# A change to a kernel

A Trainium2 kernel in Tile for eight cores. Each change is traced through the code before it is run; then its result is given, and at the end why.

## The inputs

From the reference program:

~~~python
kernel_name = 'mk_flamingo_gated_d1_seqx_r4_b92c81'
~~~

The reference program's inputs, by name, type and shape, before any split over the cores:

~~~text
x: bfloat16 [2, 1024, 256]
ctx_1024: bfloat16 [2, 77, 256]
g_xattn: bfloat16 [1]
g_ffn: bfloat16 [1]
L0_xattn_ln_gamma: bfloat16 [256]
L0_xattn_ln_beta: bfloat16 [256]
L0_xattn_w_q: bfloat16 [256, 1024]
L0_xattn_w_kv: bfloat16 [256, 2048]
L0_xattn_w_out: bfloat16 [1024, 256]
L0_xattn_b_out: bfloat16 [256]
L0_xattn_gate: bfloat16 [1]
L0_ffn_clip_x: bfloat16 [1]
L0_ffn_clip_down: bfloat16 [1]
L0_ffn_w_gate: bfloat16 [704, 256]
L0_ffn_w_up: bfloat16 [704, 256]
L0_ffn_w_down: bfloat16 [256, 704]
~~~

## The kernel

This version passes the check below.

~~~python
from concourse import mybir, bass
from concourse.libnrt import (
    PhysicalAddress,
    get_dma_mask_from_physical,
    logical_to_physical_core_id,
)
F32 = mybir.dt.float32
BF = mybir.dt.bfloat16
I16 = mybir.dt.int16
I8 = mybir.dt.int8
ALU = mybir.AluOpType
AF = mybir.ActivationFunctionType
X = mybir.AxisListType.X
EPS = 1e-5
ALL = ("core_a", "core_b", "hbm")
def input_shard_spec():
    return {
        "x": ("core_a", ("core_b", "hbm"), None),
        "ctx_1024": ("core_a", None, None),
        "L0_ffn_w_gate": (ALL, None),
        "L0_ffn_w_up": (ALL, None),
        "L0_ffn_w_down": (ALL, None),
    }
def kernel(tc, ins, outs):
    nc = tc.nc
    out = outs[0]
    V, S, G, T = nc.vector, nc.scalar, nc.gpsimd, nc.tensor
    groups = [list(range(8))]
    with (
        tc.sbuf_pool(name="sb", bufs=1) as sb,
        tc.psum_pool(name="ps", bufs=1) as ps,
        tc.manual_schedule(),
    ):
        def st(shape, dt, name):
            return sb.tile(shape, dt, name=name)
        def pt(bank, name, shape=[128, 512], dt=F32):
            return ps.tile(shape, dt, name=name, offset=bank * 2048)
        xt = st([128, 2, 256], BF, "xt")
        ctx = st([77, 256], BF, "ctxt")
        wk = [st([128, 2, 512], BF, f"wk{h}") for h in range(2)]
        wq = [st([128, 2, 512], BF, f"wq{h}") for h in range(2)]
        wv = [st([128, 2, 512], BF, f"wv{h}") for h in range(2)]
        wo = st([128, 8, 256], BF, "wo")
        bo = st([128, 256], BF, "bo")
        bo1 = st([128, 256], BF, "bo1")
        avg = st([128, 128], BF, "avg")
        gb = st([128, 2, 2], BF, "gb")
        scl = st([128, 5], BF, "scl")
        gun = st([88, 2, 256], BF, "gun")
        dn = st([32, 704], BF, "dn")
        idf = st([128, 128], F32, "idf")
        idb = st([128, 128], BF, "idb")
        wrm = st([128, 256], BF, "wrm")
        GU = st([128, 4, 704], BF, "GU")
        WD = st([128, 6, 256], BF, "WD")
        gus = st([128, 4, 88], BF, "gus")
        wds = st([128, 6, 32], BF, "wds")
        ev1 = st([128, 8], F32, "ev1")
        ev2 = st([128, 8], F32, "ev2")
        full0 = st([128, 8, 256], BF, "full0")
        full = [full0[:], wo[:]]
        nmx = [st([128, 2, 128], BF, f"nmx{g}") for g in range(4)]
        Va = [st([77, 8, 65], BF, f"Va{n}") for n in range(2)]
        mhalf = st([128, 2], F32, "mhalf")
        mone = st([128, 2], F32, "mone")
        tiny = st([128, 2], F32, "tiny")
        wps = [pt(1, "wps0", [128, 256])]
        def warm(n):
            for _ in range(n):
                T.matmul(wps[-1][:], lhsT=wrm[:, 0:128], rhs=wrm[:], start=True, stop=True)
        w_q = ins["L0_xattn_w_q"][:, :].rearrange("(c p) n -> p c n", p=128)
        w_kv = ins["L0_xattn_w_kv"][:, :].rearrange("(c p) n -> p c n", p=128)
        nc.sync.dma_start(out=xt[:], in_=ins["x"][0].rearrange("(p t) d -> p t d", t=2))
        nc.scalar.dma_start(out=ctx[:], in_=ins["ctx_1024"][0])
        for k, nm in enumerate(("ln_gamma", "ln_beta")):
            nc.scalar.dma_start(out=gb[:, k], in_=ins["L0_xattn_" + nm][:].rearrange("(c p) -> p c", p=128))
        for dst, src in ((wk[0], w_kv[:, :, 0:512]), (wv[0], w_kv[:, :, 1024:1536]), (wq[0], w_q[:, :, 0:512]),
                         (wk[1], w_kv[:, :, 512:1024]), (wq[1], w_q[:, :, 512:1024]), (wv[1], w_kv[:, :, 1536:2048])):
            nc.sync.dma_start(out=dst[:], in_=src)
        for k, nm in enumerate(("g_xattn", "L0_xattn_gate", "g_ffn", "L0_ffn_clip_x", "L0_ffn_clip_down")):
            nc.sync.dma_start(out=scl[:, k:k + 1], in_=ins[nm][:].partition_broadcast(128))
        nc.sync.dma_start(out=bo[:], in_=ins["L0_xattn_b_out"][:].partition_broadcast(128))
        nc.sync.dma_start(out=wo[:], in_=ins["L0_xattn_w_out"][:, :].rearrange("(c p) n -> p c n", p=128))
        V.memset(wrm[:], 1.0)
        V.memset(tiny[:], 0.0)
        G.memset(avg[:], 1.0 / 128.0)
        V.memset(mhalf[:], -0.5)
        V.memset(mone[:], -1.0)
        G.memset(idb[:], 0.0)
        G.affine_select(out=idb[:], in_=idb[:], compare_op=ALU.not_equal, fill=1.0, base=0,
                        pattern=[[-1, 128]], channel_multiplier=1)
        nc.gpsimd.dma_start(out=dn[:], in_=ins["L0_ffn_w_down"][:, :])
        for n in range(2):
            G.memset(Va[n][:, :, 64:65], 1.0)
        G.tensor_copy(idf[:], idb[:])
        for g in range(4):
            V.memset(nmx[g][:], 0.0)
        V.memset(full0[:], 0.0)
        S.activation(tiny[:, 1:2], tiny[:, 0:1], AF.Exp)
        warm(11)
        cp = pt(6, "cp", [128, 2, 80], BF)
        for c in range(2):
            T.transpose(cp[:, c, 0:77], ctx[:, c * 128:(c + 1) * 128], idb[0:77, 0:77])
        warm(4)
        cT = st([128, 2, 77], BF, "cT")
        sta = [st([128, 6], F32, f"sta{t}") for t in range(2)]
        mv = [st([128, 2], F32, f"mv{t}") for t in range(2)]
        ve = [st([128, 1], F32, f"ve{t}") for t in range(2)]
        rs = [st([128, 1], F32, f"rs{t}") for t in range(2)]
        xn = [st([128, 256], BF, f"xn{t}") for t in range(2)]
        V.bn_stats(sta[0][:], xt[:, 0])
        V.bn_aggr(mv[0][:], sta[0][:])
        V.bn_stats(sta[1][:], xt[:, 1])
        V.tensor_scalar(ve[0][:], mv[0][:, 1:2], 1.0 + EPS, EPS * EPS, op0=ALU.mult, op1=ALU.add)
        V.bn_aggr(mv[1][:], sta[1][:])
        V.tensor_scalar(ve[1][:], mv[1][:, 1:2], 1.0 + EPS, EPS * EPS, op0=ALU.mult, op1=ALU.add)
        V.tensor_copy(cT[:], cp[:, :, 0:77])
        for t in range(2):
            G.tensor_tensor(rs[t][:], ve[t][:], mhalf[:, 0:1], op=ALU.pow)
        nc.gpsimd.dma_start(out=gun[:, 0], in_=ins["L0_ffn_w_gate"][:, :])
        nc.gpsimd.dma_start(out=gun[:, 1], in_=ins["L0_ffn_w_up"][:, :])
        kT = [st([128, 4, 77], BF, f"kT{g}") for g in range(2)]
        def k_half(g):
            kp = pt(g, f"kp{g}")
            for j in range(4):
                for c in range(2):
                    T.matmul(kp[:, j * 77:(j + 1) * 77], lhsT=wk[g][:, c, j * 128:(j + 1) * 128],
                             rhs=cT[:, c], start=(c == 0), stop=(c == 1))
            return kp
        def k_ev(g, kp):
            S.activation(kT[g][:].rearrange("p j k -> p (j k)"), kp[:, 0:308], AF.Copy, scale=0.125)
        k_ev(0, k_half(0))
        gbf = st([128, 2, 2], F32, "gbf")
        xp = [pt(2 + c, f"xp{c}", [128, 256], BF) for c in range(2)]
        am_w = st([88, 2], F32, "am_w")
        sw = st([88, 2], F32, "sw")
        iw = st([88, 2], F32, "iw")
        am_d = [st([32, 1], F32, f"am_d{k}") for k in range(2)]
        sd = st([32, 1], F32, "sd")
        id_ = st([32, 1], F32, "id_")
        V.tensor_scalar(xn[0][:], xt[:, 0], mv[0][:, 0:1], rs[0][:, 0:1], op0=ALU.subtract, op1=ALU.mult)
        V.tensor_scalar(xn[1][:], xt[:, 1], mv[1][:, 0:1], rs[1][:, 0:1], op0=ALU.subtract, op1=ALU.mult)
        V.tensor_copy(gbf[:], gb[:])
        V.tensor_reduce(am_d[0][:], dn[:, 0:352], axis=X, op=ALU.max, apply_absolute_value=True)
        warm(2)
        for t in range(2):
            for c in range(2):
                T.transpose(xp[c][:, t * 128:(t + 1) * 128], xn[t][:, c * 128:(c + 1) * 128], idb[:])
        Vp = [pt(7 - n, f"vp{n}") for n in range(1)]
        def v_mm(n, c, lo, hi, start, stop):
            T.matmul(Vp[n][0:77, lo:hi], lhsT=cT[:, c], rhs=wv[n][:, c, lo:hi], start=start, stop=stop)
        for c in range(2):
            v_mm(0, c, 0, 512, c == 0, c == 1)
        xT = [st([128, 256], BF, f"xT{c}") for c in range(2)]
        V.tensor_scalar(xT[0][:], xp[0][:], gbf[:, 0, 0:1], gbf[:, 1, 0:1], op0=ALU.mult, op1=ALU.add)
        S.activation(xT[1][:], xp[1][:], AF.Identity, scale=gbf[:, 0, 1:2], bias=gbf[:, 1, 1:2])
        V.tensor_copy(Va[0][:, :, 0:64], Vp[0][0:77, :].rearrange("p (h d) -> p h d", d=64))
        qT = [st([128, 2, 256], BF, f"qT{q}") for q in range(4)]
        nmT = [st([128, 256], BF, f"nmT{g}") for g in range(4)]
        q0 = [st([128, 256], BF, f"q0{jj}") for jj in range(2)]
        def qv(u, jj):
            return q0[jj] if u == 0 else qT[u][:, jj]
        eT = [st([77, 2, 2, 256], BF, f"eT{u}") for u in range(4)]
        def q_mm(dst, q, jjs):
            for c in range(2):
                for n, jj in enumerate(jjs):
                    j = (q % 2) * 2 + jj
                    T.matmul(dst[:, n * 256:(n + 1) * 256], lhsT=wq[q // 2][:, c, j * 128:(j + 1) * 128], rhs=xT[c][:],
                             start=(c == 0 and n == 0), stop=(c == 1 and n == len(jjs) - 1))
        def q_unit(q, bank):
            qp = pt(bank, f"qp{q}")
            q_mm(qp, q, (0, 1))
            S.copy(qT[q][:].rearrange("p j k -> p (j k)"), qp[:])
        def s_mm(u, bank):
            sp = pt(bank, f"sp{u}", [128, 2, 512])
            for t in range(2):
                for jj in range(2):
                    for par in range(2):
                        lo, hi = par * 64, par * 64 + 64
                        o = (t * 2 + jj) * 77
                        T.matmul(sp[:, par, o:o + 77], lhsT=qv(u, jj)[lo:hi, t * 128:(t + 1) * 128],
                                 rhs=kT[u // 2][lo:hi, (u % 2) * 2 + jj], start=True, stop=True)
            return sp
        def s_max(u, sp):
            V.tensor_reduce(nmx[u][:].rearrange("p t (b q) -> p b t q", b=2)[:, :, :, 0:2],
                            sp[:, :, 0:308].rearrange("p b (t j k) -> p b t j k", t=2, k=77), axis=X, op=ALU.max, negate=True)
        def nm_mm(n, bank):
            np_ = pt(bank, f"np{n}", [128, 256], BF)
            for t in range(2):
                T.transpose(np_[:, t * 128:(t + 1) * 128], nmx[n][:, t], idb[:])
            return np_
        def e_scores(u, bank):
            sp = pt(bank, f"ep{u}", [128, 2, 512])
            for jj in range(2):
                for par in range(2):
                    lo, hi = par * 64, par * 64 + 64
                    T.matmul(sp[0:77, par, jj * 256:(jj + 1) * 256], lhsT=kT[u // 2][lo:hi, (u % 2) * 2 + jj],
                             rhs=qv(u, jj)[lo:hi, :], start=(jj == 0), stop=False)
            return sp
        def e_exp(u, sp):
            for jj in range(2):
                for par in range(2):
                    lo, hi = par * 64, par * 64 + 64
                    r = lo + jj
                    T.matmul(sp[0:77, par, jj * 256:(jj + 1) * 256], lhsT=idb[lo:hi, r:r + 1].to_broadcast([64, 77]),
                             rhs=nmT[u][lo:hi, :], start=False, stop=(jj == 1))
        def e_act(u, sp):
            S.activation(eT[u][:].rearrange("p b j s -> p b (j s)"), sp[0:77], AF.Exp)
        th = st([128, 3], F32, "th")
        c1 = st([128, 1], F32, "c1")
        sg = st([128, 2], F32, "sg")
        for jj in range(2):
            qp = pt(4 + jj, f"qp0{jj}", [128, 256])
            q_mm(qp, 0, (jj,))
            (V.tensor_copy if jj else S.copy)(q0[jj][:], qp[:])
        guq = [st([88, 256], I8, f"guq{k}") for k in range(2)]
        gud = [st([88, 256], BF, f"gud{k}") for k in range(2)]
        ids = [st([128, 128], F32, f"ids{k}") for k in range(2)]
        dnq = st([32, 704], I8, "dnq")
        dnd = st([32, 704], BF, "dnd")
        q_unit(1, 6)
        k_ev(1, k_half(1))
        V.tensor_reduce(am_d[1][:], dn[:, 352:704], axis=X, op=ALU.max, apply_absolute_value=True)
        G.tensor_scalar(sd[:], am_d[0][:], am_d[1][:, 0:1], 1.0 / 127.0, op0=ALU.max, op1=ALU.mult)
        G.tensor_tensor(id_[:], sd[:], mone[0:32, 0:1], op=ALU.pow)
        G.tensor_scalar(dnq[:], dn[:], id_[:, 0:1], None, op0=ALU.mult)
        sp0 = s_mm(0, 2)
        s_max(0, sp0)
        q_unit(2, 0)
        sp1 = s_mm(1, 4)
        s_max(1, sp1)
        q_unit(3, 6)
        S.activation(th[:], scl[:, 0:3], AF.Tanh)
        S.activation(sg[:], scl[:, 3:5], AF.Exp, scale=-1.0)
        G.tensor_tensor(c1[:], th[:, 0:1], th[:, 1:2], op=ALU.mult)
        G.tensor_scalar(bo1[:], bo[:], c1[:, 0:1], None, op0=ALU.mult)
        np0 = nm_mm(0, 7)
        V.tensor_copy(nmT[0][:], np0[:])
        sp2 = s_mm(2, 2)
        s_max(2, sp2)
        ep0 = e_scores(0, 0)
        np1 = nm_mm(1, 6)
        V.tensor_copy(nmT[1][:], np1[:])
        e_exp(0, ep0)
        e_act(0, ep0)
        sp3 = s_mm(3, 4)
        s_max(3, sp3)
        ep1 = e_scores(1, 2)
        e_exp(1, ep1)
        e_act(1, ep1)
        np2 = nm_mm(2, 7)
        V.tensor_copy(nmT[2][:], np2[:])
        V.tensor_reduce(am_w[:], gun[:], axis=X, op=ALU.max, apply_absolute_value=True)
        Vp.append(pt(6, "vp1"))
        for c in range(2):
            v_mm(1, c, 0, 256, c == 0, False)
        np3 = nm_mm(3, 0)
        V.tensor_copy(nmT[3][:], np3[:])
        V.tensor_scalar(sw[:], am_w[:], 1.0 / 127.0, None, op0=ALU.mult)
        ep2 = e_scores(2, 4)
        e_exp(2, ep2)
        e_act(2, ep2)
        for c in range(2):
            v_mm(1, c, 256, 512, False, c == 1)
        V.tensor_scalar(Va[1][:, :, 0:64], Vp[1][0:77, :].rearrange("p (h d) -> p h d", d=64), c1[0:77, 0:1], None, op0=ALU.mult)
        V.reciprocal(iw[:], sw[:])
        for k in range(2):
            G.tensor_scalar(guq[k][:], gun[:, k], iw[:, k:k + 1], None, op0=ALU.mult)
            G.tensor_scalar(gud[k][:], guq[k][:], sw[:, k:k + 1], None, op0=ALU.mult)
        G.tensor_scalar(dnd[:], dnq[:], sd[:, 0:1], None, op0=ALU.mult)
        osb = [st([128, 2, 4, 64], BF, f"osb{u}") for u in range(4)]
        oT = [st([128, 2, 2, 128], BF, f"oT{u}") for u in range(3)]
        oT3 = [st([128, 2, 128], BF, f"oT3{t}") for t in range(2)]
        def av(u, bank):
            op = pt(bank, f"av{u}", [128, 2, 512])
            for t in range(2):
                for h in range(4):
                    T.matmul(op[:, t, h * 65:(h + 1) * 65], lhsT=eT[u][:, h % 2, h // 2, t * 128:(t + 1) * 128],
                             rhs=Va[u // 2][:, (u % 2) * 4 + h], start=True, stop=True)
            return op[:, :, 0:260].rearrange("p t (h e) -> p t h e", e=65)
        def av_ev(u, ov):
            rec = st([128, 2, 4], F32, f"rec{u}")
            V.reciprocal(rec[:], ov[:, :, :, 64])
            V.tensor_tensor(osb[u][:], ov[:, :, :, 0:64],
                            rec[:].unsqueeze(3).to_broadcast([128, 2, 4, 64]), op=ALU.mult)
        def o_t(u, bank):
            tp = pt(bank, f"tp{u}", [128, 2, 2, 128], BF)
            for t in range(2):
                for jj in range(2):
                    T.transpose(tp[:, t, jj], osb[u][:, t, 2 * jj:2 * jj + 2].rearrange("p h d -> p (h d)"), idb[:])
            return tp
        def o_ev(u, tp):
            if u < 2:
                S.activation(oT[u][:], tp[:], AF.Copy, scale=c1[:, 0:1])
            elif u == 2:
                S.copy(oT[u][:], tp[:])
            else:
                for t in range(2):
                    S.copy(oT3[t][:], tp[:, t])
        def proj(u, t):
            for jj in range(2):
                T.matmul(yp[t][:, 0:256], lhsT=oT3[t][:, jj] if u == 3 else oT[u][:, t, jj], rhs=wo[:, 2 * u + jj],
                         start=False, stop=(u == 3 and jj == 1))
        def gu_t():
            gp = pt(1, "gp", [128, 4, 88], BF)
            for k in range(2):
                for c in range(2):
                    T.transpose(gp[:, 2 * k + c], gud[k][:, c * 128:(c + 1) * 128], idb[0:88, 0:88])
            V.tensor_copy(gus[:], gp[:])
        av_ev(0, av(0, 0))
        ep3 = e_scores(3, 2)
        e_exp(3, ep3)
        e_act(3, ep3)
        av_ev(1, av(1, 6))
        tp0 = o_t(0, 4)
        o_ev(0, tp0)
        ov2 = av(2, 0)
        ov3 = av(3, 2)
        av_ev(2, ov2)
        tp1 = o_t(1, 5)
        o_ev(1, tp1)
        yp = [pt(6 + t, f"yp{t}") for t in range(2)]
        for t in range(2):
            T.matmul(yp[t][:, 0:256], lhsT=idb[:], rhs=xt[:, t], start=True, stop=False)
        for t in range(2):
            T.matmul(yp[t][:, 0:256], lhsT=avg[:], rhs=bo1[:], start=False, stop=False)
        av_ev(3, ov3)
        o_ev(2, o_t(2, 0))
        for t in range(2):
            proj(0, t)
        wps.append(pt(5, "wps1", [128, 256]))
        o_ev(3, o_t(3, 4))
        V.tensor_scalar(sg[:], sg[:], 1.0, 127.0, op0=ALU.add, op1=ALU.mult)
        V.reciprocal(sg[:], sg[:])
        for k in range(2):
            V.tensor_scalar(ids[k][:], idf[:], sg[:, k:k + 1], None, op0=ALU.mult)
        for u in (1, 2):
            for t in range(2):
                proj(u, t)
        gu_t()
        for t in range(2):
            proj(3, t)
        warm(14)
        coll = tc.collective(replica_groups=groups, shared_outs=[GU[:], WD[:], ev1[:], ev2[:], full[0], full[1]], sems=6)
        cc = coll.__enter__()
        i0 = cc.remote_dma_broadcast_einops(GU[:], gus[:], remote_sem=cc.sems[0], repeat="R p a j -> S p a (R j)")
        S.activation(tiny[:, 1:2], tiny[:, 0:1], AF.Silu)
        stb = [st([128, 6], F32, f"stb{t}") for t in range(2)]
        mv2 = st([128, 2, 2], F32, "mvb")
        ve2 = st([128, 2], F32, "veb")
        rs2 = st([128, 2], F32, "rsb")
        nrs = st([128, 1], F32, "nrs")
        xc = [st([128, 256], F32, f"xc{t}") for t in range(2)]
        xn2 = [st([128, 256], F32, f"xnb{t}") for t in range(2)]
        ax = [st([128, 1], F32, f"ax{t}") for t in range(2)]
        x2 = [st([128, 256], F32, f"x2{t}") for t in range(2)]
        am1 = st([128, 1], F32, "am1")
        am1m = st([128, 1], F32, "am1m")
        for t in range(2):
            V.bn_stats(stb[t][:], yp[t][:, 0:256])
        for t in range(2):
            V.bn_aggr(mv2[:, t], stb[t][:])
        G.tensor_scalar(ve2[:], mv2[:, :, 1], EPS, None, op0=ALU.add)
        G.tensor_tensor(rs2[:], ve2[:], mhalf[:], op=ALU.pow)
        S.activation(xc[1][:], yp[1][:, 0:256], AF.Identity, scale=-1.0, bias=mv2[:, 1, 0:1])
        V.tensor_scalar(xc[0][:], yp[0][:, 0:256], mv2[:, 0, 0:1], None, op0=ALU.subtract)
        V.tensor_reduce(ax[0][:], xc[0][:], axis=X, op=ALU.max, apply_absolute_value=True)
        S.activation(xn2[0][:], xc[0][:], AF.Copy, scale=rs2[:, 0:1])
        G.tensor_tensor(am1[:], ax[0][:], rs2[:, 0:1], op=ALU.mult)
        V.tensor_reduce(ax[1][:], xc[1][:], axis=X, op=ALU.max, apply_absolute_value=True)
        G.tensor_scalar(nrs[:], rs2[:, 1:2], -1.0, None, op0=ALU.mult)
        S.activation(xn2[1][:], xc[1][:], AF.Copy, scale=nrs[:, 0:1])
        V.scalar_tensor_tensor(am1m[:], ax[1][:], rs2[:, 1:2], am1[:], op0=ALU.mult, op1=ALU.max)
        x2p = [pt(c, f"x2p{c}") for c in range(2)]
        ap1 = pt(2, "ap1", [128, 128], F32)
        T.matmul(ap1[:], lhsT=am1m[:].to_broadcast([128, 128]), rhs=ids[0][:], start=True, stop=True)
        for t in range(2):
            for c in range(2):
                T.transpose(x2p[c][:, t * 128:(t + 1) * 128], xn2[t][:, c * 128:(c + 1) * 128], idf[:])
        x2T = [st([128, 256], F32, f"x2T{c}") for c in range(2)]
        for c in range(2):
            S.copy(x2T[c][:], x2p[c][:, 0:256])
        for t in range(2):
            S.copy(x2[t][:], yp[t][:, 0:256])
        sm1 = st([128, 1], F32, "sm1")
        V.tensor_reduce(sm1[:], ap1[:], axis=X, op=ALU.max)
        i2 = cc.remote_dma_broadcast_einops(ev1[:], sm1[:], remote_sem=cc.sems[2], repeat="R p f -> S p (R f)")
        dp = pt(3, "dp", [128, 6, 32], BF)
        for c in range(5):
            T.transpose(dp[:, c], dnd[:, c * 128:(c + 1) * 128], idb[0:32, 0:32])
        for b in range(2):
            T.transpose(dp[b * 64:(b + 1) * 64, 5], dnd[:, 640:704], idb[0:32, 0:32])
        S.copy(wds[:], dp[:])
        i1 = cc.remote_dma_broadcast_einops(WD[:], wds[:], remote_sem=cc.sems[1], repeat="R p a j -> S p a (R j)")
        cc.wait_inc(cc.sems[2], i2, acquire=[ev1[:]])
        sx = st([128, 1], F32, "sx")
        isx = st([128, 1], F32, "isx")
        V.tensor_reduce(sx[:], ev1[:], axis=X, op=ALU.max)
        V.reciprocal(isx[:], sx[:])
        cc.wait_inc(cc.sems[0], i0, acquire=[GU[:]])
        xqi = [st([128, 256], I16, f"xqi{c}") for c in range(2)]
        xq = [st([128, 256], BF, f"xq{c}") for c in range(2)]
        S.activation(xqi[1][:], x2T[1][:], AF.Copy, scale=isx[:, 0:1])
        V.tensor_scalar(xqi[0][:], x2T[0][:], isx[:, 0:1], 127.0, op0=ALU.mult, op1=ALU.min)
        V.tensor_scalar(xq[0][:], xqi[0][:], -128.0, None, op0=ALU.max)
        V.tensor_scalar(xq[1][:], xqi[1][:], 127.0, -128.0, op0=ALU.min, op1=ALU.max)
        sl = [st([128, 256], F32, f"sl{k}") for k in range(6)]
        hA = st([128, 4, 256], F32, "hA")
        hB = st([128, 2, 256], F32, "hB")
        amx = st([128, 6], F32, "amx")
        uc = [st([128, 256], F32, f"uc{i}") for i in range(2)]
        am2m = st([128, 1], F32, "am2m")
        ht = {0: hA[:, 0], 2: hA[:, 1], 4: hA[:, 2], 1: hB[:, 0], 3: hB[:, 1], 5: hA[:, 3, 0:128]}
        warm(10)
        def gate_up(dst, w, i):
            for c in range(2):
                if i < 5:
                    T.matmul(dst, lhsT=GU[:, 2 * w + c, i * 128:(i + 1) * 128], rhs=xq[c][:], start=(c == 0), stop=(c == 1))
                else:
                    for t in range(2):
                        T.matmul(dst[t * 64:(t + 1) * 64, :], lhsT=GU[:, 2 * w + c, 640:704],
                                 rhs=xq[c][:, t * 128:(t + 1) * 128], start=(c == 0), stop=(c == 1))
        def h_mul(i, up):
            V.tensor_tensor(ht[i], sl[i][:, 0:256] if i < 5 else sl[i][:, 0:128], up, op=ALU.mult)
        def h_pool(i, up):
            S.copy(uc[i // 2][:], up)
            G.tensor_tensor(ht[i], sl[i][:], uc[i // 2][:], op=ALU.mult)
        def h_max(i):
            V.tensor_reduce(amx[:, i:i + 1], ht[i], axis=X, op=ALU.max, apply_absolute_value=True)
        bank = {5: (3, 4), 0: (0, 1), 1: (3, 2), 2: (0, 4), 3: (3, 6), 4: (2, 1)}
        late = {5: (5,), 0: (0,), 1: (), 2: (1, 2), 3: (), 4: (3, 4)}
        for i in (5, 0, 1, 2, 3, 4):
            n = 256 if i < 5 else 128
            gp_ = pt(bank[i][0], f"hg{i}")
            gate_up(gp_[:, 0:n], 0, i)
            S.activation(sl[i][:, 0:n], gp_[:, 0:n], AF.Silu, scale=sx[:, 0:1])
            up = pt(bank[i][1], f"hu{i}")
            gate_up(up[:, 0:n], 1, i)
            (h_pool if i in (1, 3) else h_mul)(i, up[:, 0:n])
            for j in late[i]:
                h_max(j)
        V.tensor_reduce(am2m[:], amx[:], axis=X, op=ALU.max)
        ap2 = pt(2, "ap2", [128, 128], F32)
        warm(6)
        T.matmul(ap2[:], lhsT=am2m[:].to_broadcast([128, 128]), rhs=ids[1][:], start=True, stop=True)
        sm2 = st([128, 1], F32, "sm2")
        V.tensor_reduce(sm2[:], ap2[:], axis=X, op=ALU.max)
        i3 = cc.remote_dma_broadcast_einops(ev2[:], sm2[:], remote_sem=cc.sems[3], repeat="R p f -> S p (R f)")
        cc.wait_inc(cc.sems[3], i3, acquire=[ev2[:]])
        cc.wait_inc(cc.sems[1], i1, acquire=[WD[:]])
        sh = st([128, 1], F32, "sh")
        ish = st([128, 1], F32, "ish")
        c2 = st([128, 1], F32, "c2")
        V.tensor_reduce(sh[:], ev2[:], axis=X, op=ALU.max)
        V.reciprocal(ish[:], sh[:])
        hv = [[hA[:, 0:4 - t, t * 128:(t + 1) * 128], hB[:, :, t * 128:(t + 1) * 128]] for t in range(2)]
        HI = [[st([128, 4 - t if k == 0 else 2, 128], I16, f"hi{t}{k}") for k in range(2)] for t in range(2)]
        HQ = [[st([128, 4 - t if k == 0 else 2, 128], BF, f"hq{t}{k}") for k in range(2)] for t in range(2)]
        def q_a(t, k, eng):
            if eng is S:
                S.activation(HI[t][k][:], hv[t][k], AF.Copy, scale=ish[:, 0:1])
            else:
                V.tensor_scalar(HI[t][k][:], hv[t][k], ish[:, 0:1], None, op0=ALU.mult)
        def q_b(t, k):
            V.tensor_scalar(HQ[t][k][:], HI[t][k][:], 127.0, -128.0, op0=ALU.min, op1=ALU.max)
        q_a(0, 1, S)
        q_a(0, 0, V)
        q_b(0, 0)
        q_b(0, 1)
        q_a(1, 0, S)
        q_a(1, 1, V)
        q_b(1, 1)
        q_b(1, 0)
        G.tensor_scalar(c2[:], sh[:], sx[:, 0:1], th[:, 2:3], op0=ALU.mult, op1=ALU.mult)
        yps = [[pt(b, f"yps{b}") for b in bb] for bb in ((3, 4), (6, 0))]
        warm(10)
        ys = [st([128, 256], BF, f"ys{t}") for t in range(2)]
        for t in range(2):
            first = ((0, 2, 4, 1, 3), (1, 3, 0, 2, 4))[t]
            for h in range(2):
                cs = slice(h * 128, h * 128 + 128)
                for n, i in enumerate((5,) + first if h else first + (5,)):
                    if i == 5:
                        l, r = HQ[0][0][t * 64:(t + 1) * 64, 3], WD[t * 64:(t + 1) * 64, 5, cs]
                    else:
                        l, r = HQ[t][i % 2][:, i // 2], WD[:, i, cs]
                    T.matmul(yps[t][h][:, 0:128], lhsT=l, rhs=r, start=(n == 0), stop=(n == 5))
                V.scalar_tensor_tensor(ys[t][:, cs], yps[t][h][:, 0:128], c2[:, 0:1], x2[t][:, cs], op0=ALU.mult, op1=ALU.add)
        for arm in tc.SwitchCoreId([mybir.EngineType.Pool], n=128):
            lg = arm.logical
            rank = lg % 8
            phys = lambda l: logical_to_physical_core_id(l, arm.node_id_4, trn_type="TRN2")
            dst = PhysicalAddress.from_phys(phys(lg - rank))
            mask = lambda r: get_dma_mask_from_physical(phys(lg - rank + r), dst.phys)
            for t in range(2):
                cc.remote_dma(full[t][:, rank], ys[t][:], remote_sem=cc.sems[4 + t], pid=dst.pnc, routing_id=dst.rid,
                              dma_engine_mask=mask(rank))
            if rank == 0:
                n = sum(bin(mask(r)).count("1") for r in range(8))
                for t in range(2):
                    cc.wait_inc(cc.sems[4 + t], n, acquire=[full[t]])
        coll.__exit__(None, None, None)
        ov = out[:, :, :].flatten().rearrange("(r p t d) -> t p r d", r=8, t=2, p=128)
        for t in range(2):
            nc.sync.dma_start(out=ov[t], in_=full[t])
~~~

## The check

Each version is built for the chip and then run in the instruction-level simulator with its race detector on. The run must end, and the outputs must be finite and agree with the reference within bounds. A version can fail by a data race, a semaphore race, a deadlock, NaN or inf, wrong values, a read of memory that it has not written, or a refusal by the build. The simulator fills memory that was never written with NaN and refuses most reads of bytes that still belong to an earlier tile. Tile gives a tile its slot at its first write; tiles of one tag take their slots in the order in which the code first writes them, while other ready work may be reordered; a deadlock over slots is found when the kernel is built.

## Change 1, to the kernel above

~~~diff
--- before.py
+++ after.py
@@ -187,7 +187,8 @@
         def nm_mm(n, bank):
             np_ = pt(bank, f"np{n}", [128, 256], BF)
             for t in range(2):
-                T.transpose(np_[:, t * 128:(t + 1) * 128], nmx[n][:, t], idb[:])
+                for lo in (0, 64):
+                    T.transpose(np_[:, t * 128 + lo:t * 128 + lo + 64], nmx[n][lo:lo + 64, t], idb[lo:lo + 64, lo:lo + 64])
             return np_
         def e_scores(u, bank):
             sp = pt(bank, f"ep{u}", [128, 2, 512])
@@ -239,10 +240,10 @@
         sp2 = s_mm(2, 2)
         s_max(2, sp2)
         ep0 = e_scores(0, 0)
-        np1 = nm_mm(1, 6)
-        V.tensor_copy(nmT[1][:], np1[:])
         e_exp(0, ep0)
         e_act(0, ep0)
+        np1 = nm_mm(1, 7)
+        V.tensor_copy(nmT[1][:], np1[:])
         sp3 = s_mm(3, 4)
         s_max(3, sp3)
         ep1 = e_scores(1, 2)
@@ -251,23 +252,20 @@
         np2 = nm_mm(2, 7)
         V.tensor_copy(nmT[2][:], np2[:])
         V.tensor_reduce(am_w[:], gun[:], axis=X, op=ALU.max, apply_absolute_value=True)
+        V.tensor_scalar(sw[:], am_w[:], 1.0 / 127.0, None, op0=ALU.mult)
         Vp.append(pt(6, "vp1"))
         for c in range(2):
-            v_mm(1, c, 0, 256, c == 0, False)
-        np3 = nm_mm(3, 0)
-        V.tensor_copy(nmT[3][:], np3[:])
-        V.tensor_scalar(sw[:], am_w[:], 1.0 / 127.0, None, op0=ALU.mult)
+            v_mm(1, c, 0, 512, c == 0, c == 1)
+        S.activation(Va[1][:, :, 0:64], Vp[1][0:77, :].rearrange("p (h d) -> p h d", d=64), AF.Copy, scale=c1[0:77, 0:1])
         ep2 = e_scores(2, 4)
         e_exp(2, ep2)
         e_act(2, ep2)
-        for c in range(2):
-            v_mm(1, c, 256, 512, False, c == 1)
-        V.tensor_scalar(Va[1][:, :, 0:64], Vp[1][0:77, :].rearrange("p (h d) -> p h d", d=64), c1[0:77, 0:1], None, op0=ALU.mult)
+        np3 = nm_mm(3, 7)
         V.reciprocal(iw[:], sw[:])
+        V.tensor_copy(nmT[3][:], np3[:])
         for k in range(2):
             G.tensor_scalar(guq[k][:], gun[:, k], iw[:, k:k + 1], None, op0=ALU.mult)
             G.tensor_scalar(gud[k][:], guq[k][:], sw[:, k:k + 1], None, op0=ALU.mult)
-        G.tensor_scalar(dnd[:], dnq[:], sd[:, 0:1], None, op0=ALU.mult)
         osb = [st([128, 2, 4, 64], BF, f"osb{u}") for u in range(4)]
         oT = [st([128, 2, 2, 128], BF, f"oT{u}") for u in range(3)]
         oT3 = [st([128, 2, 128], BF, f"oT3{t}") for t in range(2)]
@@ -307,8 +305,8 @@
                 for c in range(2):
                     T.transpose(gp[:, 2 * k + c], gud[k][:, c * 128:(c + 1) * 128], idb[0:88, 0:88])
             V.tensor_copy(gus[:], gp[:])
+        ep3 = e_scores(3, 2)
         av_ev(0, av(0, 0))
-        ep3 = e_scores(3, 2)
         e_exp(3, ep3)
         e_act(3, ep3)
         av_ev(1, av(1, 6))
@@ -370,6 +368,7 @@
         V.tensor_reduce(ax[1][:], xc[1][:], axis=X, op=ALU.max, apply_absolute_value=True)
         G.tensor_scalar(nrs[:], rs2[:, 1:2], -1.0, None, op0=ALU.mult)
         S.activation(xn2[1][:], xc[1][:], AF.Copy, scale=nrs[:, 0:1])
+        S.activation(dnd[:], dnq[:], AF.Copy, scale=sd[:, 0:1])
         V.scalar_tensor_tensor(am1m[:], ax[1][:], rs2[:, 1:2], am1[:], op0=ALU.mult, op1=ALU.max)
         x2p = [pt(c, f"x2p{c}") for c in range(2)]
         ap1 = pt(2, "ap1", [128, 128], F32)
@@ -390,8 +389,6 @@
             T.transpose(dp[:, c], dnd[:, c * 128:(c + 1) * 128], idb[0:32, 0:32])
         for b in range(2):
             T.transpose(dp[b * 64:(b + 1) * 64, 5], dnd[:, 640:704], idb[0:32, 0:32])
-        S.copy(wds[:], dp[:])
-        i1 = cc.remote_dma_broadcast_einops(WD[:], wds[:], remote_sem=cc.sems[1], repeat="R p a j -> S p a (R j)")
         cc.wait_inc(cc.sems[2], i2, acquire=[ev1[:]])
         sx = st([128, 1], F32, "sx")
         isx = st([128, 1], F32, "isx")
@@ -401,6 +398,8 @@
         xqi = [st([128, 256], I16, f"xqi{c}") for c in range(2)]
         xq = [st([128, 256], BF, f"xq{c}") for c in range(2)]
         S.activation(xqi[1][:], x2T[1][:], AF.Copy, scale=isx[:, 0:1])
+        S.copy(wds[:], dp[:])
+        i1 = cc.remote_dma_broadcast_einops(WD[:], wds[:], remote_sem=cc.sems[1], repeat="R p a j -> S p a (R j)")
         V.tensor_scalar(xqi[0][:], x2T[0][:], isx[:, 0:1], 127.0, op0=ALU.mult, op1=ALU.min)
         V.tensor_scalar(xq[0][:], xqi[0][:], -128.0, None, op0=ALU.max)
         V.tensor_scalar(xq[1][:], xqi[1][:], 127.0, -128.0, op0=ALU.min, op1=ALU.max)
~~~

### Trace

1. The hunks, in the diff's order.
- `nm_mm`: each 128×128 transpose becomes two. `nmx[n][lo:lo + 64, t]` goes through `idb[lo:lo + 64, lo:lo + 64]` into `np_` columns `t * 128 + lo` to `+64`, for lo = 0 and 64. One BF tile, one bank.
- `np1` moves after `e_act(0, ep0)` and goes from bank 6 to bank 7.
- `sw` moves up. `vp1` (bank 6) is done as two full 512-column matmuls. `Va[1]` is written by ScalarE. `np3` moves from bank 0 to bank 7, after `e_act(2, ep2)`.
- GpSimd `dnd` is removed.
- `ep3 = e_scores(3, 2)` (banks 2, 3) moves before `av(0, 0)` (banks 0, 1).
- `dnd` is now made by `S.activation(dnd[:], dnq[:], AF.Copy, scale=sd[:, 0:1])` after `xn2[1]`.
- `wds` and the broadcast `i1` move after the waits on `sems[2]` and `sems[0]` and after `xqi[1]`.

2. Shapes and values in `nm_mm`. With lo = 0, the input is partitions 0–63 of `nmx[n]`, [64, 128], the identity is [64, 64], and the output is `np_[:, 0:64]`, [128, 64]. With lo = 64, the input is partitions 64–127, the identity block is the diagonal one at 64, and the output is `np_[:, 64:128]`. For t = 1 the columns are 128:192 and 192:256. All 256 columns are covered. The 64 BF elements start at byte offsets 0, 128, 256 and 384, all 4-byte aligned with even runs, so the paired 2-byte writing of a transpose puts each element in place. `idb` carries ones on its whole diagonal. The arithmetic is the same as before.

3. Can the four transposes of one `nm_mm` be in flight together in one bank? Before the change each transpose took 128 partitions of input, so it used all row groups and nothing could run beside it. Now the contraction is 64 rows. The operands of lo = 0 start at partition 0, so the row tile is at 0. Those of lo = 64 start at partition 64, so the row tile is at 64. The Trainium skill's TensorE page says that tiles in distinct row groups run concurrently, starting about 4 ns apart, though they start and complete in program order. Each streams 64 columns, far more than 4 ns, so the second writes PSUM while the first still does.

4. Which memory do the two writes touch? `np_ = pt(bank, ...)` is a [128, 256] BF tile of 512 bytes per partition, at `offset=bank * 2048`. For `np0`, all four outputs lie in bank 7, bytes 0–511, on partitions 0–127, so in all four quadrants. The writes of lo = 0 and lo = 64 are in the same bank and the same quadrants, at different columns. The Trainium skill's PSUM page says that different row tiles may not access one PSUM bank at the same time, that disjoint columns still collide, and that two TensorE writes from different row tiles of one tiling mode into one bank × quadrant raise the collision error.

5. Does something put an order between them? Both are on `T`, in the same loop body, with no read between; `V.tensor_copy(nmT[0][:], np0[:])` comes only after all four. Here the two instructions of one engine, `T`, with disjoint columns get no semaphore, and queue order is all they get. The dependency tracking keeps two engines apart in one bank, but its stated exception is exactly two TensorE writes from different row tiles into one bank. `tc.manual_schedule()` leaves the written order. Nothing closes this.

6. Do the unchanged 64-row matmuls have the same form? In `s_mm` the output is `sp[:, par, o:o + 77]` on a [128, 2, 512] F32 tile: par = 0 is in `bank`, par = 1 in `bank + 1`. In `e_scores` and `e_exp` the output is `sp[0:77, par, ...]`, again one bank per row tile. In the down projection, i = 5 uses rows 0–63 for t = 0 and rows 64–127 for t = 1, into different `yps` banks; its neighbours in those banks take all 128 rows and so share row groups with it. The `dp[b * 64:(b + 1) * 64, 5]` transposes share the row tile at 0. Thus within each of these groups the 64-row tiles have their own banks, and the new `nm_mm` alone mixes them.

7. Bank moves. `np1` in bank 7 follows `np0`, which `nmT[0]` read earlier, and `np2` follows `nmT[1]`, `np3` follows `nmT[2]`. `vp1` in bank 6 follows `qp3`, read by `S.copy(qT[3])`. `av(1, 6)` covers banks 6 and 7, written after `Va[1]` and `nmT[3]` have been issued as readers. `ep3` in banks 2 and 3 follows `e_act(1, ep1)`. These cross-engine reuses are tracked, so they close.

8. `Va[1]` on ScalarE reads PSUM [77, 8, 64] and writes BF to SBUF with the [77, 1] pointer `c1[0:77, 0:1]`; `c1` was made by GpSimd long before. Legal. `vp1` has start on c = 0, stop on c = 1, over all 512 columns: one full bank, one group. `sw` still follows `am_w`, and `iw` follows `sw`.

9. `dnd` on ScalarE: `dnq` is int8 in SBUF, computed in fp32, times `sd` per partition, out as BF; the product is that of the removed line. It is written before the `dp` transposes read it. No gap.

10. `i1` after the waits: could cores wait on each other? The waits on `sems[2]` and `sems[0]` need only `i2` and `i0`, which every core sends beforehand. `sems[1]` is awaited after `i3`, later than the moved send. No cycle. `dp` in bank 3 is read by `S.copy(wds[:], dp[:])` before `hg5` is written there in the code, and the tracking holds that.

11. Weighing. The moves, the engine changes and the later broadcast all close. The one open place is steps 3 to 5: from `nm_mm(0, 7)` on, two TensorE writes from row tiles 0 and 64 go into bank 7 across all four quadrants, with nothing between them but issue order. It occurs on every schedule, four times in the kernel. The values would be right if nothing collided, so the first failure expected is the race detector reporting a PSUM bank conflict at the first `nm_mm`.

Verdict before the run: it fails with a data race (chance of passing: 14 in 100).

### Result

The version failed with a data race.

~~~text
concourse.bass_interp.WorkerRaceCondition: Worker process crashed during simulation: 1 (exit code 1), 2 (exit code 1), 3 (exit code 1), 4 (exit code 1), 5 (exit code 1), 6 (exit code 1), 7 (exit code 1), 8 (exit code 1)
Worker 1 raised bass_rust.PsumBankConflict: PSUM bank conflict (core 0): PE WRITE(np0_343) and the earlier PE WRITE(np0_343) both use PSUM bank 7, partitions 0-31, and nothing orders them: the earlier instruction is PE instruction #148 and engine PE is only synchronized with PE instructions through #114. PSUM collision: two Tensor Engine matmuls from different row tiles (stationary operands at SBUF partitions 0 and 64, tiling mode 64x128) write the same PSUM bank quadrant (partitions 0-127 and 0-127) without ordering. The PE array runs different row tiles of one tiling mode concurrently; on tr [cut]
Prior Instruction I-344 :  PE Matmult out=[dt.bfloat16@np0_343_set:[[256, 128], [1, 64]]] in=[dt.bfloat16@idb_119_set:[[128, 64], [1, 64]], dt.bfloat16@nmx0_128_set:[[256, 64], [1, 128]]] start_tensor_calc=True stop_tensor_calc=True is_transpose=True tile_size=(64, 128) tile_position=(0, 0) ldweights=False  layer=timed_kernel
Current Instruction I-345 :  PE Matmult out=[dt.bfloat16@np0_343_set+64:[[256, 128], [1, 64]]] in=[dt.bfloat16@idb_119_set+8256:[[128, 64], [1, 64]], dt.bfloat16@nmx0_128_set+16384:[[256, 64], [1, 128]]] start_tensor_calc=True stop_tensor_calc=True is_transpose=True tile_size=(64, 128) tile_position=(64, 0) ldweights=False  layer=timed_kernel
Prior Instruction Traceback:
File "kernel.py", line 238, in kernel
np0 = nm_mm(0, 7)
File "kernel.py", line 191, in nm_mm
T.transpose(np_[:, t * 128 + lo:t * 128 + lo + 64], nmx[n][lo:lo + 64, t], idb[lo:lo + 64, lo:lo + 64])
~~~

## Trying a fix

Steps 3 to 5 found it: I-344 and I-345 are the lo = 0 and lo = 64 transposes of `np0`, at tile positions (0, 0) and (64, 0), unordered in bank 7. All four `nm_mm` calls need one row tile per bank; the split line is the fault.

~~~diff
--- before.py
+++ after.py
@@ -188,6 +188,5 @@
             np_ = pt(bank, f"np{n}", [128, 256], BF)
             for t in range(2):
-                for lo in (0, 64):
-                    T.transpose(np_[:, t * 128 + lo:t * 128 + lo + 64], nmx[n][lo:lo + 64, t], idb[lo:lo + 64, lo:lo + 64])
+                T.transpose(np_[:, t * 128:(t + 1) * 128], nmx[n][:, t], idb[:])
             return np_
         def e_scores(u, bank):
~~~

Each transpose again contracts all 128 rows, so no second row tile writes the bank, in any of the four calls. The values and the 512-byte tile stay. The bank moves, the ScalarE work and the later `i1` remain and run past the first conflict for the first time. Their reuses are tracked and the sends form no cycle, so a hidden second fault is the smaller risk. Chance of passing: 88 in 100.

The patched version passed the check.

The pass confirms that restoring the full 128-row transpose removes the conflict, and that the rest of the change, run together, meets no other fault in the simulator; the patched version was not run on a chip. The patch cures the fault and adds no wait. It gives up the split of `nm_mm` into 64-row transposes, and keeps the bank moves, the ScalarE work and the later `i1`. No other printed place needs mending.

## Why change 1 failed

The Trainium skill's PSUM page gives the rule: different row tiles must not write one bank and quadrant at the same time, and disjoint columns do not help. Before the change each transpose took all 128 rows, so no separate row tile existed in `nm_mm`, and queue order was enough.

The fault is not the simulator's alone: for two such TensorE writes that page reports error 1004 at 4 or more fp32 columns per matmul, and silently wrong sums at 1–2.

The trace in hindsight. Steps 3 to 5 decided it, and they hold. Step 11's count of four is right for the calls of `nm_mm`, all now in bank 7; each call writes such a pair for both values of `t`, and its lo = 64 transpose of t = 0 and lo = 0 transpose of t = 1 are a further pair in the same bank, so one call has several pairs.

Steps 7 to 10 on the bank moves, `Va[1]`, `dnd` and `i1`, are borne out in the simulator by the patched version, which keeps those changes. What they do on a chip is not run. Step 5 rests partly on the documented exception for row tiles, which the message matches.

To carry over. When a change splits a TensorE matmul or transpose by its input partitions, check that the pieces of one tiling mode starting at different row tiles write different PSUM banks or quadrants, or that a wait or an explicit drain orders them; disjoint columns of one bank and quadrant and issue order do not separate them.
